# A change to a kernel

A Trainium2 kernel in Tile for eight cores. Each change is traced through the code before it is run; then its result is given, and at the end why.

## The inputs

From the reference program:

~~~python
kernel_name = 'mk_adj_preln_d4_adj_256_d86bb6'
~~~

The reference program's inputs, by name, type and shape, before any split over the cores:

~~~text
x: bfloat16 [128, 64, 256]
adj: bfloat16 [64, 64]
L0_gnn_W1: bfloat16 [512, 256]
L0_gnn_b1: bfloat16 [512]
L0_gnn_g1: bfloat16 [512]
L0_gnn_be1: bfloat16 [512]
L0_gnn_W2: bfloat16 [256, 512]
L0_gnn_b2: bfloat16 [256]
L0_gnn_g2: bfloat16 [256]
L0_gnn_be2: bfloat16 [256]
L1_gnn_Wg0: bfloat16 [256, 256]
L1_gnn_bg0: bfloat16 [256]
L1_gnn_Wg1: bfloat16 [256, 256]
L1_gnn_bg1: bfloat16 [256]
L1_gnn_Wih: bfloat16 [4, 1024, 256]
L1_gnn_Whh: bfloat16 [4, 1024, 256]
L1_gnn_bih: bfloat16 [4, 1024]
L1_gnn_bhh: bfloat16 [4, 1024]
L2_gnn_Wqkv: bfloat16 [256, 768]
L2_gnn_Wo: bfloat16 [256, 256]
L3_gnn_W: bfloat16 [256, 768]
~~~

## The kernel

This version passes the check below.

~~~python
import ml_dtypes
import numpy as np
from concourse import mybir
from concourse.libnrt import PhysicalAddress
from concourse.replica_groups import get_dma_mask_from_physical, logical_to_physical_core_id
F32 = mybir.dt.float32
BF16 = mybir.dt.bfloat16
AF = mybir.ActivationFunctionType
OP = mybir.AluOpType
AX = mybir.AxisListType
EPS = 1e-5
NEG = -1e30
NCH = 4
TOK = 1024
TC_ = TOK // NCH
NB = TC_ // 64
NT = TC_ // 128
GROUPS = [list(range(8))]
GI, GF, GG, GO = 0, 1, 2, 3
ORDER = {1: (GF, GI, GG, GO), 2: (GF, GI, GG, GO), 3: (GF, GI, GG, GO), 4: (GF, GI, GO, GG)}
TILES = {p: [(gi, m) for gi in ORDER[p] for m in range(2)] for p in ORDER}
C_ID, C_IDH, C_NOTI, C_BLK, C_CD, C_CO, C_ID2, C_CAU, C_CAUT, C_E, C_ONES = 0, 128, 256, 384, 512, 640, 768, 832, 896, 960, 992
C_ALL = 994
def const_table():
    t = np.zeros((128, C_ALL), np.float32)
    eye = np.eye(128, dtype=np.float32)
    t[:, C_ID:C_ID + 128] = eye
    t[:, C_IDH:C_IDH + 128] = 0.5 * eye
    blk = np.kron(np.eye(2, dtype=np.float32), np.ones((64, 64), np.float32))
    t[:, C_NOTI:C_NOTI + 128] = 1.0 - eye
    t[:, C_BLK:C_BLK + 128] = blk
    t[:, C_CD:C_CD + 128] = eye - 1.0 / 256
    t[:, C_CO:C_CO + 128] = -1.0 / 256
    i = np.arange(128)[:, None] % 64
    j = np.arange(64)[None, :]
    t[:, C_ID2:C_ID2 + 64] = i == j
    t[:, C_CAU:C_CAU + 64] = np.where(j <= i, 0.0, NEG)
    t[:, C_CAUT:C_CAUT + 64] = np.where(j >= i, 0.0, NEG)
    for p in range(4):
        for n, (gi, m) in enumerate(TILES[p + 1]):
            mi = gi * 2 + m
            sc = 1.0 if gi == GG else 0.5
            t[p * 8 + mi, C_E + p * 8 + n] = sc
            t[32 + p * 8 + mi, C_E + p * 8 + n] = sc
    t[:, C_ONES] = 1.0
    t[:, C_ONES + 1] = 1.0 / 256
    return t.astype(ml_dtypes.bfloat16)
def input_shard_spec():
    return {"x": (("core_a", "core_b", "hbm"), None, None)}
def kernel(tc, ins, outs):
    nc = tc.nc
    out = outs[0]
    V, S, G, PE, SP = nc.vector, nc.scalar, nc.gpsimd, nc.tensor, nc.sync
    import contextlib
    with contextlib.ExitStack() as es:
        cp = es.enter_context(tc.tile_pool(name="const", bufs=1))
        pw = es.enter_context(tc.tile_pool(name="wraw", bufs=1))
        sm = es.enter_context(tc.tile_pool(name="small", bufs=4))
        pp = es.enter_context(tc.psum_pool(name="ps", bufs=4))
        es_a = es.enter_context(contextlib.ExitStack())
        pa = es_a.enter_context(tc.tile_pool(name="pha", bufs=1))
        def C(shape, dt, name):
            return cp.tile(shape, dt, name=name)
        def A(shape, dt, name):
            return pa.tile(shape, dt, name=name)
        def W(shape, dt, name):
            return pw.tile(shape, dt, name=name)
        psel = [("ps0", "ps1")]
        pcnt = [0]
        def PS(tags=None):
            tags = tags or psel[0]
            pcnt[0] += 1
            return pp.tile([128, 512], F32, name="ps", tag=tags[pcnt[0] % len(tags)], bufs=2)
        ctab = nc.inline_tensor(const_table(), name="ctab")
        cst = C([128, C_ALL], BF16, "cst")
        G.dma_start(out=cst[:, 0:C_NOTI + 128], in_=ctab[:, 0:C_NOTI + 128])
        x_sb = A([128, 8, 256], BF16, "x_sb")
        xf = ins["x"].rearrange("b n d -> (b n) d").rearrange("(t p) d -> p t d", p=128)
        for i in range(4):
            SP.dma_start(out=x_sb[:, 2 * i:2 * i + 2, :], in_=xf[:, 2 * i:2 * i + 2, :])
        an = C([128, 128], BF16, "an")
        V.memset(an[:], 0.0)
        S.dma_start(out=an[0:64, 0:64], in_=ins["adj"][:, :])
        S.dma_start(out=an[64:128, 64:128], in_=ins["adj"][:, :])
        w1_sb = A([128, 4, 256], BF16, "w1_sb")
        S.dma_start(out=w1_sb[:], in_=ins["L0_gnn_W1"].rearrange("(m p) d -> p m d", p=128))
        w2_sb = A([128, 2, 512], BF16, "w2_sb")
        S.dma_start(out=w2_sb[:], in_=ins["L0_gnn_W2"].rearrange("(m p) d -> p m d", p=128))
        rows = C([128, 128], BF16, "rows")
        G.memset(rows[:], 0.0)
        mhalf = C([128, 8], F32, "mhalf")
        G.memset(mhalf[:], -0.5)
        SP.dma_start(out=rows[64:68, :], in_=ins["L0_gnn_g1"].rearrange("(m q) -> m q", q=128))
        SP.dma_start(out=rows[68:72, :], in_=ins["L0_gnn_be1"].rearrange("(m q) -> m q", q=128))
        SP.dma_start(out=rows[72:74, :], in_=ins["L0_gnn_g2"].rearrange("(m q) -> m q", q=128))
        SP.dma_start(out=rows[74:76, :], in_=ins["L0_gnn_be2"].rearrange("(m q) -> m q", q=128))
        SP.dma_start(out=rows[0:32, :], in_=ins["L1_gnn_bih"].rearrange("a (m q) -> (a m) q", q=128))
        SP.dma_start(out=rows[32:64, :], in_=ins["L1_gnn_bhh"].rearrange("a (m q) -> (a m) q", q=128))
        SP.dma_start(out=cst[:, C_BLK:C_ALL], in_=ctab[:, C_BLK:C_ALL])
        wraw = {}
        gate = [None]
        def gated(t):
            if gate[0] is not None:
                with tc.issue_after(gate[0].ins):
                    V.memset(t[:, 0, 0:1], 0.0)
        def load_lstm(p):
            both = W([128, 2, 8, 256], BF16, "wraw%d" % p) if p else W([128, 1, 8, 256], BF16, "wraw0")
            t = both[:, 0]
            gated(t)
            SP.dma_start(out=t[:], in_=ins["L1_gnn_Wih"][p].rearrange("(m q) d -> q m d", q=128))
            wraw[(p, 0)] = t
            if p > 0:
                t = both[:, 1]
                gated(t)
                SP.dma_start(out=t[:], in_=ins["L1_gnn_Whh"][p].rearrange("(m q) d -> q m d", q=128))
                wraw[(p, 1)] = t
        load_lstm(0)
        wg = []
        for i in range(2):
            t = C([128, 2, 256], BF16, "wg%d" % i)
            SP.dma_start(out=t[:], in_=ins["L1_gnn_Wg%d" % i].rearrange("(k p) d -> p k d", p=128))
            wg.append(t)
        bgb = C([128, 512], BF16, "bgb")
        for i in range(2):
            SP.dma_start(out=bgb[:, i * 256:(i + 1) * 256], in_=ins["L1_gnn_bg%d" % i].rearrange("(a d) -> a d", a=1).broadcast_to([128, 256]))
        load_lstm(1)
        load_lstm(2)
        ident = cst[:, C_ID:C_ID + 128]
        identh = cst[:, C_IDH:C_IDH + 128]
        blk1 = cst[:, C_BLK:C_BLK + 128]
        cdiag = cst[:, C_CD:C_CD + 128]
        coff = cst[:, C_CO:C_CO + 128]
        id2 = cst[:, C_ID2:C_ID2 + 64]
        ones_col = cst[:, C_ONES + 1:C_ONES + 2]
        adjT = C([128, 128], BF16, "adjT")
        dsum = C([128, 1], F32, "dsum")
        junk = C([128, 128], BF16, "djunk")
        deg = C([128, 1], F32, "deg")
        dinv = C([128, 1], F32, "dinv")
        ddi = C([128, 128], BF16, "ddi")
        ahT = C([128, 128], BF16, "ahT")
        dps = PS()
        PE.matmul(dps[:, 0:128], lhsT=an[:], rhs=ident, start=True, stop=True)
        V.scalar_tensor_tensor(junk[:], an[:], 1.0, cst[:, C_NOTI:C_NOTI + 128], op0=OP.mult, op1=OP.mult, accum_out=dsum[:])
        V.tensor_scalar(adjT[:], dps[:, 0:128], 1.0, 0.0, op0=OP.mult, op1=OP.add, accum_out=deg[:])
        V.scalar_tensor_tensor(deg[:], deg[:], 1.0, dsum[:], op0=OP.add, op1=OP.add)
        G.tensor_tensor(dinv[:], deg[:], mhalf[:, 0:1], op=OP.pow)
        ddi_i = V.tensor_scalar_mul(ddi[:], ident, dinv[:])
        dps2 = PS()
        PE.matmul(dps2[:, 0:128], lhsT=an[:], rhs=ddi[:], start=True, stop=False)
        dps2_i = PE.matmul(dps2[:, 0:128], lhsT=ident, rhs=ddi[:], start=False, stop=True)
        with tc.high_priority(offset=60):
            V.tensor_scalar_mul(ahT[:], dps2[:, 0:128], dinv[:])
        def wtrans(dst_slices, srcs, scale=None, eng=None, halves=()):
            ps = PS(("ps2", "ps3"))
            n = len(srcs)
            for i, s in enumerate(srcs):
                PE.matmul(ps[:, i * 128:(i + 1) * 128], lhsT=s, rhs=identh if i in halves else ident, start=True, stop=True)
            if scale is None:
                if eng is S:
                    S.copy(dst_slices, ps[:, :n * 128])
                else:
                    V.tensor_copy(dst_slices, ps[:, :n * 128])
            else:
                if eng is S:
                    S.activation(dst_slices, ps[:, :n * 128], AF.Copy, scale=scale)
                else:
                    V.tensor_scalar_mul(dst_slices, ps[:, :n * 128], scale)
        st = C([128, 8, 6], F32, "ln0_st")
        mv = C([128, 8, 2], F32, "ln0_mv")
        ve = C([128, 8], F32, "ln0_ve")
        rs0 = C([128, 8], F32, "ln0_rs")
        nm0 = C([128, 8], F32, "ln0_nm")
        agg = A([128, 2, TOK], BF16, "agg")
        with tc.high_priority(offset=60):
            w1T = A([128, 2, 512], BF16, "w1T")
            for k in range(2):
                wtrans(w1T[:, k, :], [w1_sb[:, m, k * 128:(k + 1) * 128] for m in range(4)], eng=S)
        y1 = A([128, 4, TOK], BF16, "y1")
        st1 = C([128, 4, 2, 6], F32, "st1")
        y1mm = [None, None]
        hts, ats = [], []
        for half in range(2):
            sl = slice(half * 4, half * 4 + 4)
            with tc.issue_after(ddi_i.ins) if half else contextlib.nullcontext():
                for t in range(half * 4, half * 4 + 4):
                    V.bn_stats(st[:, t, :], x_sb[:, t, :])
                    V.bn_aggr(mv[:, t, :], st[:, t, :])
            V.tensor_scalar_mul(nm0[:, sl], mv[:, sl, 0], -1.0)
            G.tensor_scalar_add(ve[:, sl], mv[:, sl, 1], EPS)
            pow0 = G.tensor_tensor(rs0[:, sl], ve[:, sl], mhalf[:, 0:4], op=OP.pow)
            for t in range(half * 4, half * 4 + 4):
                h = pa.tile([128, 256], BF16, name="h0", tag="h0", bufs=8)
                if t % 2 == 0:
                    V.tensor_scalar(h[:], x_sb[:, t, :], mv[:, t, 0:1], 0.0, op0=OP.subtract, op1=OP.max)
                else:
                    S.activation(h[:], x_sb[:, t, :], AF.Relu, bias=nm0[:, t:t + 1])
                hts.append(h)
            for t in range(half * 4, half * 4 + 4):
                a = pa.tile([128, 128], BF16, name="at", tag="at", bufs=8)
                V.tensor_scalar_mul(a[:], ahT[:], rs0[:, t:t + 1])
                ats.append(a)
            for k in range(2):
                ps = PS()
                for i, t in enumerate(range(half * 4, half * 4 + 4)):
                    PE.matmul(ps[:, i * 128:(i + 1) * 128], lhsT=hts[t][:, k * 128:(k + 1) * 128],
                              rhs=ats[t][:], start=True, stop=True)
                S.copy(agg[:, k, half * 512:(half + 1) * 512], ps[:])
            for m in range(4):
                ps = PS()
                for k in range(2):
                    y1mm[half] = PE.matmul(ps[:], lhsT=w1T[:, k, m * 128:(m + 1) * 128],
                              rhs=agg[:, k, half * 512:(half + 1) * 512], start=(k == 0), stop=(k == 1))
                V.bn_stats(st1[:, m, half, :], ps[:])
                S.copy(y1[:, m, half * 512:(half + 1) * 512], ps[:])
        with tc.issue_after(y1mm[0].ins):
            w2T = A([128, 4, 256], BF16, "w2T")
            for kk in range(2):
                wtrans(w2T[:, 2 * kk:2 * kk + 2, :].rearrange("p k f -> p (k f)"),
                       [w2_sb[:, m, k * 128:(k + 1) * 128] for k in (2 * kk, 2 * kk + 1) for m in range(2)], eng=S)
        m2 = C([128, 64], BF16, "m2")
        m2T = C([128, 64], BF16, "m2T")
        m3 = C([128, 64], BF16, "m3")
        m3T = C([128, 64], BF16, "m3T")
        with tc.issue_after(pow0.ins):
            for hf in range(2):
                ph = slice(64 * hf, 64 * hf + 64)
                G.tensor_add(m2[ph, :], cst[ph, C_CAU:C_CAU + 64], an[ph, ph])
                G.tensor_add(m2T[ph, :], cst[ph, C_CAUT:C_CAUT + 64], adjT[ph, ph])
                G.tensor_scalar(m3[ph, :], an[ph, ph], 0.0, NEG, op0=OP.is_equal, op1=OP.mult)
                G.tensor_scalar(m3T[ph, :], adjT[ph, ph], 0.0, NEG, op0=OP.is_equal, op1=OP.mult)
        cols = C([128, 76], F32, "cols")
        ps = PS()
        PE.matmul(ps[:, 0:76], lhsT=rows[:, :], rhs=cst[:, 0:76], start=True, stop=True)
        S.copy(cols[:], ps[:, 0:76])
        g1c, be1c, g2c, be2c = cols[:, 64:68], cols[:, 68:72], cols[:, 72:74], cols[:, 74:76]
        lb = C([128, 32], F32, "lstm_b")
        G.tensor_add(lb[:], cols[:, 0:32], cols[:, 32:64])
        lbv = lb.rearrange("p (a g m) -> p a g m", a=4, g=4) if False else lb[:].rearrange("p (a g m) -> p a g m", a=4, g=4)
        for gi in (0, 1, 3):
            G.tensor_scalar_mul(lbv[:, :, gi, :], lbv[:, :, gi, :], 0.5)
        def exchange(loc, shape, name):
            n = shape[0] * shape[1] * shape[2]
            every = C([128, 8] + list(shape), F32, name)
            ev = every[:].rearrange("p r a b c -> p r (a b c)")
            lc = loc[:].rearrange("p a b c -> p (a b c)")
            with tc.collective(replica_groups=GROUPS, shared_outs=[ev], sems=1) as cc:
                (recv,) = cc.sems
                inc = cc.remote_dma_broadcast_einops(ev, lc, remote_sem=recv, repeat="R p f -> S p R f")
                cc.wait_inc(recv, inc, acquire=[ev])
            return every
        last_aggr = [None]
        def bn_coef(every, nm, g, b, name):
            bmv = C([128, nm, 2], F32, name + "_mv")
            brs = C([128, nm], F32, name + "_rs")
            for m0 in range(0, nm, 2):
                for m in range(m0, m0 + 2):
                    last_aggr[0] = V.bn_aggr(bmv[:, m, :], every[:, :, m, :, :])
                V.tensor_scalar_add(brs[:, m0:m0 + 2], bmv[:, m0:m0 + 2, 1], EPS)
                G.tensor_tensor(brs[:, m0:m0 + 2], brs[:, m0:m0 + 2], mhalf[:, 0:2], op=OP.pow)
            sc = C([128, nm], F32, name + "_sc")
            V.tensor_mul(sc[:], brs[:], g)
            tmp = C([128, nm], F32, name + "_tmp")
            V.tensor_mul(tmp[:], bmv[:, :, 0], sc[:])
            sh = C([128, nm], F32, name + "_sh")
            V.tensor_sub(sh[:], b, tmp[:])
            return sc, sh
        ev1 = exchange(st1, (4, 2, 6), "ev1")
        xT = C([128, 2, TOK], BF16, "xT")
        with tc.issue_after(y1mm[0].ins):
            for k in range(2):
                for half in range(2):
                    ps = PS(("ps2", "ps3"))
                    for i in range(4):
                        PE.matmul(ps[:, i * 128:(i + 1) * 128], lhsT=x_sb[:, half * 4 + i, k * 128:(k + 1) * 128],
                                  rhs=ident, start=True, stop=True)
                    S.copy(xT[:, k, half * 512:(half + 1) * 512], ps[:])
        wT = {}
        cnt = [0]
        def lstm_w(p, s, ks, eng):
            if (p, s) not in wT:
                wT[(p, s)] = C([128, 2, 8, 128], BF16, "wT%d%d" % (p, s))
            dst = wT[(p, s)]
            for k in ks:
                for mm in range(2):
                    if p == 0 and mm == 0:
                        ms = (0, 1)
                    else:
                        ms = (4 * mm, 4 * mm + 1, 4 * mm + 2, 4 * mm + 3)
                    wtrans(dst[:, k, ms[0]:ms[-1] + 1, :].rearrange("p m f -> p (m f)"),
                           [wraw[(p, s)][:, m, k * 128:(k + 1) * 128] for m in ms],
                           eng=eng, halves=[i for i, m in enumerate(ms) if m // 2 != GG])
        lstm_w(0, 0, (0, 1), V)
        for sd in range(2):
            lstm_w(1, sd, (1,), S)
        lstm_w(2, 0, (0, 1), S)
        sc1, sh1 = bn_coef(ev1, 4, g1c, be1c, "bn1")
        gate[0] = last_aggr[0]
        load_lstm(3)
        wqkv = W([128, 2, 768], BF16, "wqkv")
        gated(wqkv)
        SP.dma_start(out=wqkv[:], in_=ins["L2_gnn_Wqkv"].rearrange("(k p) d -> p k d", p=128))
        wo = W([128, 2, 256], BF16, "wo")
        gated(wo)
        SP.dma_start(out=wo[:], in_=ins["L2_gnn_Wo"].rearrange("(k p) d -> p k d", p=128))
        w3 = C([128, 2, 768], BF16, "w3")
        gated(w3)
        SP.dma_start(out=w3[:], in_=ins["L3_gnn_W"].rearrange("(k p) d -> p k d", p=128))
        h1 = A([128, 4, TOK], BF16, "h1")
        for half in range(2):
            hs = slice(half * 512, (half + 1) * 512)
            for m in range(4):
                if m % 2 == 0:
                    V.tensor_scalar(h1[:, m, hs], y1[:, m, hs], sc1[:, m:m + 1], sh1[:, m:m + 1], op0=OP.mult, op1=OP.add)
                    lastv = V.tensor_scalar_max(h1[:, m, hs], h1[:, m, hs], 0.0)
                else:
                    lasts = S.activation(h1[:, m, hs], y1[:, m, hs], AF.Relu, bias=sh1[:, m:m + 1], scale=sc1[:, m:m + 1])
        y2 = C([128, 2, TOK], BF16, "y2")
        st2 = C([128, 2, 2, 6], F32, "st2")
        for half in range(2):
            for m in range(2):
                ps = PS()
                for k in range(4):
                    PE.matmul(ps[:], lhsT=w2T[:, k, m * 128:(m + 1) * 128],
                              rhs=h1[:, k, half * 512:(half + 1) * 512], start=(k == 0), stop=(k == 3))
                V.bn_stats(st2[:, m, half, :], ps[:])
                lasts2 = S.copy(y2[:, m, half * 512:(half + 1) * 512], ps[:])
        with tc.issue_after(lastv.ins), tc.high_priority(offset=-4000):
            for sd in range(2):
                lstm_w(1, sd, (0,), V)
        ev2 = exchange(st2, (2, 2, 6), "ev2")
        with tc.issue_after(lasts2.ins):
            lstm_w(2, 1, (0, 1), S)
            lstm_w(3, 0, (0, 1), S)
            lstm_w(3, 1, (0, 1), S)
        Mw = C([128, 2, 256], BF16, "Mw")
        Wvo = C([128, 2, 256], BF16, "Wvo")
        wqT = W([128, 2, 256], BF16, "wqT")
        wkT = W([128, 2, 256], BF16, "wkT")
        wvT = W([128, 2, 256], BF16, "wvT")
        def fold_weights(after):
            with tc.issue_after(after.ins):
                for i, (dst, scl) in enumerate(((wqT, 1.0 / 16), (wkT, None), (wvT, None))):
                    wtrans(dst[:].rearrange("p k f -> p (k f)"),
                           [wqkv[:, e, i * 256 + c * 128:i * 256 + (c + 1) * 128] for c in range(2) for e in range(2)],
                           scale=scl, eng=V)
                for dst, l, r in ((Mw, wqT, wkT), (Wvo, wvT, wo)):
                    ps = PS(("ps2", "ps3"))
                    for e in range(2):
                        for c in range(2):
                            PE.matmul(ps[:, e * 256:(e + 1) * 256], lhsT=l[:, c, e * 128:(e + 1) * 128], rhs=r[:, c, :],
                                      start=(c == 0), stop=(c == 1))
                    V.tensor_copy(dst[:].rearrange("p k f -> p (k f)"), ps[:])
        v2e = C([128, 8, 2, 258], BF16, "v2e")
        v3e = C([128, 8, 2, 4, 66], BF16, "v3e")
        kex = C([128, 2, 16, 2, 64], BF16, "kex")
        def fill_buffers(after):
            with tc.issue_after(after.ins):
                G.memset(v2e[:].rearrange("p a b c -> p (a b c)").bitcast(F32), 0.0)
                G.memset(v2e[0:64, :, 0, 256:257], 1.0)
                G.memset(v2e[64:128, :, 1, 256:257], 1.0)
                G.memset(kex[:].rearrange("p a b c d -> p (a b c d)").bitcast(F32), 0.0)
                G.memset(v3e[:].rearrange("p a b c d -> p (a b c d)").bitcast(F32), 0.0)
                G.memset(v3e[0:64, :, 0, :, 64:65], 1.0)
                G.memset(v3e[64:128, :, 1, :, 64:65], 1.0)
        sc2, sh2 = bn_coef(ev2, 2, g2c, be2c, "bn2")
        es_a.close()
        wk = es.enter_context(tc.tile_pool(name="work", bufs=3, reuse_waits="tile"))
        x1T = wk.tile([128, 2, TOK], BF16, name="x1T", bufs=1)
        last_mm = [None]
        last_pow = [None]
        def stage_gcn(c):
            cs = slice(c * TC_, (c + 1) * TC_)
            def B(name):
                return wk.tile([128, 2, 256], BF16, name=name, tag="big%d" % c, bufs=6)
            def flat(t):
                return t[:].rearrange("p a b -> p (a b)")
            for k in range(2):
                V.tensor_scalar(x1T[:, k, cs], y2[:, k, cs], sc2[:, k:k + 1], sh2[:, k:k + 1], op0=OP.mult, op1=OP.add)
            V.tensor_add(x1T[:, :, cs], x1T[:, :, cs], xT[:, :, cs])
            r, sq = B("r1"), B("sq1")
            ps = PS()
            for m in range(2):
                for k in range(2):
                    PE.matmul(ps[:, m * TC_:(m + 1) * TC_], lhsT=(cdiag if k == m else coff), rhs=x1T[:, k, cs], start=(k == 0), stop=(k == 1))
            S.activation(flat(sq), ps[:], AF.Square)
            V.tensor_scalar_max(flat(r), ps[:], 0.0)
            psv = PS()
            for t in range(NT):
                for k in range(2):
                    PE.matmul(psv[:, t:t + 1], lhsT=sq[:, k, t * 128:(t + 1) * 128], rhs=ones_col, start=(k == 0), stop=(k == 1))
            ve1 = sm.tile([128, NT], F32, name="ve1", tag="ve%d" % c)
            V.tensor_scalar_add(ve1[:], psv[:, 0:NT], EPS)
            rs1 = sm.tile([128, NT], F32, name="rs1", tag="rs%d" % c)
            pow1 = last_pow[0] = G.tensor_tensor(rs1[:], ve1[:], mhalf[:, 0:NT], op=OP.pow)
            if c == 1:
                fill_buffers(pow1)
            cur = r
            for li in range(2):
                u = B("u")
                ps = PS()
                for t in range(NT):
                    for k in range(2):
                        PE.matmul(ps[:, t * 256:(t + 1) * 256], lhsT=cur[:, k, t * 128:(t + 1) * 128], rhs=wg[li][:, k, :],
                                  start=(k == 0), stop=(k == 1))
                if li == 0:
                    for t in range(NT):
                        V.scalar_tensor_tensor(u[:, t, :], ps[:, t * 256:(t + 1) * 256], rs1[:, t:t + 1], bgb[:, 0:256], op0=OP.mult, op1=OP.add)
                else:
                    V.tensor_add(u[:], ps[:].rearrange("p (t f) -> p t f", t=NT), bgb[:, 256:512].unsqueeze(1).broadcast_to([128, NT, 256]))
                nxt = B("gh") if li == 0 else wk.tile([128, 2, TC_], BF16, name="hfin", tag="hfin%d" % c, bufs=1)
                ps = PS()
                for k in range(2):
                    for t in range(NT):
                        last_mm[0] = PE.matmul(ps[:, k * TC_ + t * 128:k * TC_ + (t + 1) * 128], lhsT=u[:, t, k * 128:(k + 1) * 128], rhs=adjT[:], start=True, stop=True)
                S.activation(flat(nxt), ps[:], AF.Relu)
                cur = nxt
            return cur
        def stage_lstm(c, h):
            hv = h[:].rearrange("p k (b n) -> p k b n", b=NB)
            for p in range(1, 5):
                nw = 64 // p
                N = NB * nw
                wi = wT[(p - 1, 0)]
                wh = wT.get((p - 1, 1))
                cap = min(512 // N, 8)
                tl = TILES[p]
                hprev = None
                cprev = None
                for t in range(p):
                    psel[0] = ("ps%d" % c,)
                    merged = p > 1 and (t == 0 or p > 2)
                    tiles = [n for n in range(8) if t > 0 or tl[n][0] != GF]
                    slot = {n: i for i, n in enumerate(tiles)}
                    if p == 1:
                        xin = [h[:, k, :] for k in range(2)]
                    else:
                        xin = [hv[:, k, :, t:t + p * (nw - 1) + 1:p] for k in range(2)]
                    g_sb = wk.tile([128, len(tiles), N], BF16, name="g", tag="g%d" % c, bufs=1)
                    banks = [tiles[i:i + cap] for i in range(0, len(tiles), cap)]
                    pss = {}
                    def xpart(bi):
                        ps = PS()
                        pss[bi] = ps
                        bk = banks[bi]
                        first = True
                        if merged:
                            e0 = C_E + (p - 1) * 8
                            PE.matmul(ps[:, 0:len(bk) * N].rearrange("q (a w) -> q a w", w=N), lhsT=rows[:],
                                      rhs=cst[:, e0 + bk[0]:e0 + bk[-1] + 1].unsqueeze(2).broadcast_to([128, len(bk), N]),
                                      start=True, stop=False, skip_group_check=True)
                            first = False
                        for i, n in enumerate(bk):
                            mi = tl[n][0] * 2 + tl[n][1]
                            pv = ps[:, i * N:(i + 1) * N]
                            if p > 1:
                                pv = pv.rearrange("q (b w) -> q b w", b=NB)
                            for k in range(2):
                                PE.matmul(pv, lhsT=wi[:, k, mi, :], rhs=xin[k], start=first, stop=(t == 0 and k == 1), skip_group_check=True)
                                first = False
                    def hpart(bi):
                        ps = pss[bi]
                        bk = banks[bi]
                        if t > 0:
                            for i, n in enumerate(bk):
                                mi = tl[n][0] * 2 + tl[n][1]
                                for k in range(2):
                                    PE.matmul(ps[:, i * N:(i + 1) * N], lhsT=wh[:, k, mi, :], rhs=hprev[:, k, :], start=False, stop=(k == 1), skip_group_check=True)
                        if merged:
                            S.activation(g_sb[:, slot[bk[0]]:slot[bk[0]] + len(bk), :].rearrange("q a w -> q (a w)"), ps[:, 0:len(bk) * N], AF.Tanh)
                        else:
                            for i, n in enumerate(bk):
                                mi = tl[n][0] * 2 + tl[n][1]
                                S.activation(g_sb[:, slot[n], :], ps[:, i * N:(i + 1) * N], AF.Tanh, bias=lb[:, (p - 1) * 8 + mi:(p - 1) * 8 + mi + 1])
                    if p > 1:
                        for bi in range(len(banks)):
                            xpart(bi)
                        for bi in range(len(banks)):
                            hpart(bi)
                    else:
                        for bi in range(len(banks)):
                            xpart(bi)
                            hpart(bi)
                    def G_(gi):
                        o = slot[tl.index((gi, 0))]
                        return g_sb[:, o:o + 2, :]
                    def fix(ap):
                        V.tensor_scalar(ap, ap, 0.5, 0.5, op0=OP.mult, op1=OP.add)
                    cn = wk.tile([128, 2, N], BF16, name="cn", tag="cn%d" % c, bufs=2)
                    if t > 0:
                        fc = wk.tile([128, 2, N], BF16, name="fc", tag="fc%d" % c, bufs=1)
                        if p >= 2:
                            fix(g_sb[:, 0:6 if p == 4 else 4, :])
                            V.tensor_mul(fc[:], G_(GF), cprev[:])
                        else:
                            fix(G_(GF))
                            V.tensor_mul(fc[:], G_(GF), cprev[:])
                            fix(G_(GI))
                        V.tensor_mul(cn[:], G_(GI), G_(GG))
                        V.tensor_add(cn[:], cn[:], fc[:])
                    else:
                        if p == 4:
                            fix(g_sb[:, 0:4, :])
                        else:
                            fix(G_(GI))
                        V.tensor_mul(cn[:], G_(GI), G_(GG))
                    th = wk.tile([128, 2, N], BF16, name="th", tag="th%d" % c, bufs=1)
                    S.activation(th[:], cn[:], AF.Tanh)
                    if p != 4:
                        fix(G_(GO))
                    cprev = cn
                    if t == p - 1:
                        if p == 1:
                            V.tensor_mul(h[:], G_(GO), th[:])
                        else:
                            for k in range(2):
                                V.tensor_mul(hv[:, k, :, t:t + p * (nw - 1) + 1:p],
                                             G_(GO)[:, k, :].rearrange("q (b w) -> q b w", b=NB),
                                             th[:, k, :].rearrange("q (b w) -> q b w", b=NB))
                    else:
                        hn = wk.tile([128, 2, N], BF16, name="hn", tag="hn%d" % c, bufs=2)
                        V.tensor_mul(hn[:], G_(GO), th[:])
                        hprev = hn
                    yield 1
        UT = 2
        UTOK = 256
        UB = 4
        par = [0]
        def UL(shape, name):
            if name in ("x2", "lr", "hT", "qT", "x3", "q3", "dm8", "pt8"):
                return wk.tile(shape, BF16, name=name, tag="big%d" % par[0], bufs=6)
            return wk.tile(shape, BF16, name=name, tag="u%d_%s" % (par[0], name), bufs=1)
        def SL(shape, dt, name):
            return sm.tile(shape, dt, name=name, tag="u%d_%s" % (par[0], name), bufs=2)
        def ln_tok(xt):
            st_ = SL([128, UT, 6], F32, "lst")
            mv_ = SL([128, UT, 2], F32, "lmv")
            r = UL([128, UT, 256], "lr")
            rs_ = SL([128, UT], F32, "lrs")
            for t in range(UT):
                V.bn_stats(st_[:, t, :], xt[:, t, :])
            for t in range(UT):
                V.bn_aggr(mv_[:, t, :], st_[:, t, :])
            G.tensor_scalar_add(rs_[:], mv_[:, :, 1], EPS)
            G.tensor_tensor(rs_[:], rs_[:], mhalf[:, 0:UT], op=OP.pow)
            for t in range(UT):
                V.tensor_scalar(r[:, t, :], xt[:, t, :], mv_[:, t, 0:1], rs_[:, t:t + 1], op0=OP.subtract, op1=OP.mult)
            yield
            hT = UL([128, 2, UTOK], "hT")
            ps = PS()
            for t in range(UT):
                for k in range(2):
                    PE.matmul(ps[:, k * UTOK + t * 128:k * UTOK + (t + 1) * 128], lhsT=r[:, t, k * 128:(k + 1) * 128], rhs=ident, start=True, stop=True)
            S.activation(hT[:].rearrange("p k j -> p (k j)"), ps[:], AF.Relu)
            return hT
        def proj(w, o0, hT):
            ps = PS()
            for m in range(2):
                for k in range(2):
                    PE.matmul(ps[:, m * UTOK:(m + 1) * UTOK], lhsT=w[:, k, o0 + m * 128:o0 + (m + 1) * 128], rhs=hT[:, k, :], start=(k == 0), stop=(k == 1))
            return ps
        def vproj(w, o0, hT):
            ps = PS()
            for j in range(UT):
                for k in range(2):
                    PE.matmul(ps[:, j * 256:(j + 1) * 256], lhsT=hT[:, k, j * 128:(j + 1) * 128], rhs=w[:, k, o0:o0 + 256], start=(k == 0), stop=(k == 1))
            return ps
        def softmax_T(sps, blocks, pst):
            mx = SL([128, blocks], BF16, "mx%d" % blocks)
            V.tensor_reduce(mx[:], sps[:, 0:blocks * 64].rearrange("p (a j) -> p a j", j=64), axis=AX.X, op=OP.max, negate=True)
            dm = UL([128, blocks, 64], "dm%d" % blocks)
            V.tensor_mul(dm[:], id2.unsqueeze(1).broadcast_to([128, blocks, 64]), mx[:].unsqueeze(2).broadcast_to([128, blocks, 64]))
            yield
            PE.matmul(pst[:, 0:blocks * 64], lhsT=blk1, rhs=dm[:].rearrange("p a j -> p (a j)"), start=False, stop=True, skip_group_check=True)
            pt = UL([128, blocks, 64], "pt%d" % blocks)
            S.activation(pt[:].rearrange("p a j -> p (a j)"), pst[:, 0:blocks * 64], AF.Exp)
            return pt
        def stage_attn2(u, h):
            sl = u
            t0 = 0
            g0 = u * UTOK
            x2 = UL([128, UT, 256], "x2")
            ps = PS()
            first = True
            for src, o in ((x1T, g0), (h, t0)):
                for j in range(UT):
                    for k in range(2):
                        PE.matmul(ps[:, j * 256 + k * 128:j * 256 + (k + 1) * 128], lhsT=src[:, k, o + j * 128:o + (j + 1) * 128],
                                  rhs=ident, start=first, stop=(src is h), skip_group_check=True)
                        first = False
            S.copy(x2[:].rearrange("p t f -> p (t f)"), ps[:])
            yield
            hT = yield from ln_tok(x2)
            yield
            ps = proj(Mw, 0, hT)
            qT = UL([128, 2, UTOK], "qT")
            S.copy(qT[:].rearrange("p k j -> p (k j)"), ps[:])
            yield
            ps = vproj(Wvo, 0, hT)
            psv = ps[:].rearrange("p (t f) -> p t f", t=2)
            S.copy(v2e[0:64, 2 * sl:2 * sl + 2, 0, 0:256], psv[0:64])
            S.copy(v2e[64:128, 2 * sl:2 * sl + 2, 1, 0:256], psv[64:128])
            yield
            psS, psT = PS(), PS()
            for ps, msk in ((psS, m2), (psT, m2T)):
                for hf in range(2):
                    PE.matmul(ps[64 * hf:64 * hf + 64, 0:UT * 64].rearrange("p (a j) -> p a j", j=64), lhsT=ident[:, 64 * hf:64 * hf + 64],
                              rhs=msk[:].unsqueeze(1).broadcast_to([128, UT, 64]), start=True, stop=False, skip_group_check=True)
            for dst, lt, rt in ((psS, qT, hT), (psT, hT, qT)):
                for pr in range(UT):
                    for k in range(2):
                        for hf in range(2):
                            bs = slice((2 * pr + hf) * 64, (2 * pr + hf + 1) * 64)
                            PE.matmul(dst[64 * hf:64 * hf + 64, pr * 64:(pr + 1) * 64], lhsT=lt[:, k, bs], rhs=rt[:, k, bs],
                                      start=False, stop=(k == 1 and dst is psS), skip_group_check=True)
            yield
            pt = yield from softmax_T(psS, UT, psT)
            x3 = UL([128, UT, 256], "x3")
            yield
            for t in range(UT):
                ps = PS()
                for hf in range(2):
                    PE.matmul(ps[64 * hf:64 * hf + 64, 0:257], lhsT=pt[:, t, :], rhs=v2e[:, 2 * sl + t, hf, 0:257], start=True, stop=True)
                rc = SL([128, 1], F32, "rc2")
                V.reciprocal(rc[:], ps[:, 256:257])
                V.scalar_tensor_tensor(x3[:, t, :], ps[:, 0:256], rc[:], x2[:, t, :], op0=OP.mult, op1=OP.add)
            return x3
        def stage_attn3(u, x3, of):
            sl = u
            hT = yield from ln_tok(x3)
            yield
            ps = proj(w3, 0, hT)
            q3 = UL([128, 2, UTOK], "q3")
            S.activation(q3[:].rearrange("p k j -> p (k j)"), ps[:], AF.Copy, scale=0.125)
            yield
            ps = proj(w3, 256, hT)
            psv = ps[:].rearrange("p (m b j) -> p m b j", m=2, j=64)
            S.copy(kex[0:64, :, sl * UB:(sl + 1) * UB, 0, :], psv[0:64])
            V.tensor_copy(kex[64:128, :, sl * UB:(sl + 1) * UB, 1, :], psv[64:128])
            yield
            ps = vproj(w3, 512, hT)
            psv = ps[:].rearrange("p (t h d) -> p t h d", t=2, h=4)
            S.copy(v3e[0:64, 2 * sl:2 * sl + 2, 0, :, 0:64], psv[0:64])
            S.copy(v3e[64:128, 2 * sl:2 * sl + 2, 1, :, 0:64], psv[64:128])
            yield
            psS, psT = PS(), PS()
            for ps, msk in ((psS, m3), (psT, m3T)):
                for hf in range(2):
                    PE.matmul(ps[64 * hf:64 * hf + 64, :].rearrange("p (a j) -> p a j", j=64), lhsT=ident[:, 64 * hf:64 * hf + 64],
                              rhs=msk[:].unsqueeze(1).broadcast_to([128, 8, 64]), start=True, stop=False, skip_group_check=True)
            for j in range(UT):
                for m in range(2):
                    for hf in range(2):
                        b = j * 2 + hf
                        bs = slice(b * 64, (b + 1) * 64)
                        o0 = j * 256 + m * 128
                        PE.matmul(psS[64 * hf:64 * hf + 64, o0:o0 + 128], lhsT=q3[:, m, bs], rhs=kex[:, m, sl * UB + b, :, :].rearrange("p a j -> p (a j)"),
                                  start=False, stop=True, skip_group_check=True)
            for j in range(UT):
                for m in range(2):
                    for h2 in range(2):
                        for hf in range(2):
                            b = j * 2 + hf
                            bs = slice(b * 64, (b + 1) * 64)
                            o0 = j * 256 + m * 128 + h2 * 64
                            PE.matmul(psT[64 * hf:64 * hf + 64, o0:o0 + 64], lhsT=kex[:, m, sl * UB + b, h2, :], rhs=q3[:, m, bs],
                                      start=False, stop=False, skip_group_check=True)
            yield
            pt = yield from softmax_T(psS, 8, psT)
            yield
            for t in range(UT):
                ps = PS()
                for h in range(4):
                    for hf in range(2):
                        PE.matmul(ps[64 * hf:64 * hf + 64, h * 66:h * 66 + 65], lhsT=pt[:, t * 4 + h, :], rhs=v3e[:, 2 * sl + t, hf, h, 0:65],
                                  start=True, stop=True)
                psv = ps[:, 0:264].rearrange("p (h d) -> p h d", h=4)
                rc = SL([128, 4], F32, "rc3")
                V.reciprocal(rc[:], psv[:, :, 64])
                y3 = UL([128, 4, 64], "y3")
                V.tensor_mul(y3[:], psv[:, :, 0:64], rc[:].unsqueeze(2).broadcast_to([128, 4, 64]))
                (G if u < 2 else V).tensor_add(of[:, t, :], y3[:].rearrange("p h d -> p (h d)"), x3[:, t, :])
        def stage_out(u, of):
            src = of[:].rearrange("p t f -> p (t f)")
            dst = recvs[u]
            for arm in tc.SwitchCoreId([mybir.EngineType.Pool]):
                base = arm.logical - arm.logical % 8
                phys = [logical_to_physical_core_id(base + r, arm.node_id_4) for r in range(8)]
                to = PhysicalAddress.from_phys(phys[0], node_id=arm.node_id_4)
                masks = [get_dma_mask_from_physical(q, phys[0]) for q in phys]
                rank = arm.logical % 8
                cc.remote_dma(dst[:, rank, :], src, remote_sem=cc.sems[u], pid=to.pnc, routing_id=arm.pa.rid, dma_engine_mask=masks[rank])
                if rank == 0:
                    cc.wait_inc(cc.sems[u], sum(bin(m).count("1") for m in masks), acquire=[dst[:]])
            ov = out.rearrange("b n d -> (b n) d").rearrange("(r u t p) d -> u p r t d", r=8, u=4, p=128)
            for r in range(8):
                (SP if r % 2 else S if u == 3 else SP).dma_start(out=ov[u, :, r], in_=dst[:, r, :].rearrange("p (t d) -> p t d", d=256))
        def unit(u):
            x3 = yield from stage_attn2(u, hs[u])
            yield "mid"
            of = UL([128, UT, 256], "of")
            yield from stage_attn3(u, x3, of)
            ofs[u] = of
        ofs = {}
        gens = {}
        def half(u):
            psel[0] = ("ps%d" % u,)
            par[0] = u
            gen = gens.setdefault(u, unit(u))
            while next(gen, "mid") != "mid":
                pass
        hs = []
        for c in range(NCH):
            psel[0] = ("ps%d" % c,)
            hs.append(stage_gcn(c))
            if c == 0:
                first_gcn = last_mm[0]
        fold_weights(first_gcn)
        lags = (0, 1, 2, 3)
        gens_l = [stage_lstm(c, hs[c]) for c in range(NCH)]
        for r in range(10 + max(lags)):
            for c in range(NCH):
                if 0 <= r - lags[c] < 10:
                    next(gens_l[c])
        recvs = [wk.tile([128, 8, UT * 256], BF16, name="recv%d" % u, bufs=1) if u < 2 else
                 pw.tile([128, 8, UT * 256], BF16, name="recv%d" % u, tag="wraw%d" % (u - 1), bufs=1) for u in range(4)]
        with tc.issue_after(last_pow[0].ins):
            for t in recvs:
                G.memset(t[:].rearrange("p a b -> p (a b)").bitcast(F32), 0.0)
        cc = es.enter_context(tc.collective(replica_groups=GROUPS, shared_outs=[t[:] for t in recvs], sems=4))
        half(0)
        half(1)
        half(2)
        half(3)
        half(0)
        half(1)
        half(2)
        stage_out(0, ofs[0])
        half(3)
        stage_out(1, ofs[1])
        stage_out(2, ofs[2])
        stage_out(3, ofs[3])
~~~

## The check

Each version is built for the chip and then run in the instruction-level simulator with its race detector on. The run must end, and the outputs must be finite and agree with the reference within bounds. A version can fail by a data race, a semaphore race, a deadlock, NaN or inf, wrong values, a read of memory that it has not written, or a refusal by the build. The simulator fills memory that was never written with NaN and refuses most reads of bytes that still belong to an earlier tile. Tile gives a tile its slot at its first write; tiles of one tag take their slots in the order in which the code first writes them, while other ready work may be reordered; a deadlock over slots is found when the kernel is built.

## Change 1, to the kernel above

~~~diff
--- before.py
+++ after.py
@@ -220,15 +220,14 @@
                        [w2_sb[:, m, k * 128:(k + 1) * 128] for k in (2 * kk, 2 * kk + 1) for m in range(2)], eng=S)
         m2 = C([128, 64], BF16, "m2")
         m2T = C([128, 64], BF16, "m2T")
-        m3 = C([128, 64], BF16, "m3")
-        m3T = C([128, 64], BF16, "m3T")
+        m3 = C([128, 2, 64], BF16, "m3")
         with tc.issue_after(pow0.ins):
             for hf in range(2):
                 ph = slice(64 * hf, 64 * hf + 64)
                 G.tensor_add(m2[ph, :], cst[ph, C_CAU:C_CAU + 64], an[ph, ph])
                 G.tensor_add(m2T[ph, :], cst[ph, C_CAUT:C_CAUT + 64], adjT[ph, ph])
-                G.tensor_scalar(m3[ph, :], an[ph, ph], 0.0, NEG, op0=OP.is_equal, op1=OP.mult)
-                G.tensor_scalar(m3T[ph, :], adjT[ph, ph], 0.0, NEG, op0=OP.is_equal, op1=OP.mult)
+                G.tensor_scalar(m3[ph, 0, :], an[ph, ph], 0.0, NEG, op0=OP.is_equal, op1=OP.mult)
+                G.tensor_scalar(m3[ph, 1, :], adjT[ph, ph], 0.0, NEG, op0=OP.is_equal, op1=OP.mult)
         cols = C([128, 76], F32, "cols")
         ps = PS()
         PE.matmul(ps[:, 0:76], lhsT=rows[:, :], rhs=cst[:, 0:76], start=True, stop=True)
@@ -353,13 +352,11 @@
                     V.tensor_copy(dst[:].rearrange("p k f -> p (k f)"), ps[:])
         v2e = C([128, 8, 2, 258], BF16, "v2e")
         v3e = C([128, 8, 2, 4, 66], BF16, "v3e")
-        kex = C([128, 2, 16, 2, 64], BF16, "kex")
         def fill_buffers(after):
             with tc.issue_after(after.ins):
                 G.memset(v2e[:].rearrange("p a b c -> p (a b c)").bitcast(F32), 0.0)
                 G.memset(v2e[0:64, :, 0, 256:257], 1.0)
                 G.memset(v2e[64:128, :, 1, 256:257], 1.0)
-                G.memset(kex[:].rearrange("p a b c d -> p (a b c d)").bitcast(F32), 0.0)
                 G.memset(v3e[:].rearrange("p a b c d -> p (a b c d)").bitcast(F32), 0.0)
                 G.memset(v3e[0:64, :, 0, :, 64:65], 1.0)
                 G.memset(v3e[64:128, :, 1, :, 64:65], 1.0)
@@ -527,8 +524,8 @@
         UB = 4
         par = [0]
         def UL(shape, name):
-            if name in ("x2", "lr", "hT", "qT", "x3", "q3", "dm8", "pt8"):
-                return wk.tile(shape, BF16, name=name, tag="big%d" % par[0], bufs=6)
+            if name in ("x2", "lr", "hT", "qT", "x3", "q3", "k3", "dm8", "pt8"):
+                return wk.tile(shape, BF16, name=name, tag="big%d" % par[0], bufs=7)
             return wk.tile(shape, BF16, name=name, tag="u%d_%s" % (par[0], name), bufs=1)
         def SL(shape, dt, name):
             return sm.tile(shape, dt, name=name, tag="u%d_%s" % (par[0], name), bufs=2)
@@ -634,45 +631,42 @@
             S.activation(q3[:].rearrange("p k j -> p (k j)"), ps[:], AF.Copy, scale=0.125)
             yield
             ps = proj(w3, 256, hT)
-            psv = ps[:].rearrange("p (m b j) -> p m b j", m=2, j=64)
-            S.copy(kex[0:64, :, sl * UB:(sl + 1) * UB, 0, :], psv[0:64])
-            V.tensor_copy(kex[64:128, :, sl * UB:(sl + 1) * UB, 1, :], psv[64:128])
+            k3 = UL([128, 2, UTOK], "k3")
+            S.copy(k3[:].rearrange("p k j -> p (k j)"), ps[:])
             yield
             ps = vproj(w3, 512, hT)
             psv = ps[:].rearrange("p (t h d) -> p t h d", t=2, h=4)
             S.copy(v3e[0:64, 2 * sl:2 * sl + 2, 0, :, 0:64], psv[0:64])
             S.copy(v3e[64:128, 2 * sl:2 * sl + 2, 1, :, 0:64], psv[64:128])
             yield
-            psS, psT = PS(), PS()
-            for ps, msk in ((psS, m3), (psT, m3T)):
-                for hf in range(2):
-                    PE.matmul(ps[64 * hf:64 * hf + 64, :].rearrange("p (a j) -> p a j", j=64), lhsT=ident[:, 64 * hf:64 * hf + 64],
-                              rhs=msk[:].unsqueeze(1).broadcast_to([128, 8, 64]), start=True, stop=False, skip_group_check=True)
-            for j in range(UT):
-                for m in range(2):
+            pss = [PS()[:].rearrange("p (s a j) -> p s a j", s=2, j=64) for _ in range(2)]
+            for ps in pss:
+                PE.matmul(ps, lhsT=ident, rhs=m3[:].unsqueeze(2).broadcast_to([128, 2, 4, 64]), start=True, stop=False, skip_group_check=True)
+            for st, (lt, rt) in enumerate(((q3, k3), (k3, q3))):
+                for a in range(4):
                     for hf in range(2):
-                        b = j * 2 + hf
-                        bs = slice(b * 64, (b + 1) * 64)
-                        o0 = j * 256 + m * 128
-                        PE.matmul(psS[64 * hf:64 * hf + 64, o0:o0 + 128], lhsT=q3[:, m, bs], rhs=kex[:, m, sl * UB + b, :, :].rearrange("p a j -> p (a j)"),
-                                  start=False, stop=True, skip_group_check=True)
-            for j in range(UT):
-                for m in range(2):
-                    for h2 in range(2):
-                        for hf in range(2):
-                            b = j * 2 + hf
+                        b = (a // 2) * 2 + hf
+                        for par2 in range(2):
+                            rows_ = slice(64 * par2, 64 * par2 + 64)
                             bs = slice(b * 64, (b + 1) * 64)
-                            o0 = j * 256 + m * 128 + h2 * 64
-                            PE.matmul(psT[64 * hf:64 * hf + 64, o0:o0 + 64], lhsT=kex[:, m, sl * UB + b, h2, :], rhs=q3[:, m, bs],
-                                      start=False, stop=False, skip_group_check=True)
-            yield
-            pt = yield from softmax_T(psS, 8, psT)
+                            PE.matmul(pss[par2][64 * hf:64 * hf + 64, st, a, :], lhsT=lt[rows_, a % 2, bs], rhs=rt[rows_, a % 2, bs],
+                                      start=False, stop=(st == 0), skip_group_check=True)
+            yield
+            dm = UL([128, 2, 4, 64], "dm8")
+            pt = UL([128, 2, 4, 64], "pt8")
+            mx = SL([128, 2, 4], BF16, "mx8")
+            for par2 in range(2):
+                V.tensor_reduce(mx[:, par2, :], pss[par2][:, 0], axis=AX.X, op=OP.max, negate=True)
+                V.tensor_mul(dm[:, par2], id2.unsqueeze(1).broadcast_to([128, 4, 64]), mx[:, par2, :].unsqueeze(2).broadcast_to([128, 4, 64]))
+            for par2 in range(2):
+                PE.matmul(pss[par2][:, 1], lhsT=blk1, rhs=dm[:, par2], start=False, stop=True, skip_group_check=True)
+                S.activation(pt[:, par2], pss[par2][:, 1], AF.Exp)
             yield
             for t in range(UT):
                 ps = PS()
                 for h in range(4):
                     for hf in range(2):
-                        PE.matmul(ps[64 * hf:64 * hf + 64, h * 66:h * 66 + 65], lhsT=pt[:, t * 4 + h, :], rhs=v3e[:, 2 * sl + t, hf, h, 0:65],
+                        PE.matmul(ps[64 * hf:64 * hf + 64, h * 66:h * 66 + 65], lhsT=pt[:, h % 2, t * 2 + h // 2, :], rhs=v3e[:, 2 * sl + t, hf, h, 0:65],
                                   start=True, stop=True)
                 psv = ps[:, 0:264].rearrange("p (h d) -> p h d", h=4)
                 rc = SL([128, 4], F32, "rc3")
~~~

### Trace

1. The hunks in order.
- Masks: `m3` becomes [128, 2, 64], with plane 0 the old `m3` and plane 1 the old `m3T`. GpSimd writers only.
- `kex` ([128, 2, 16, 2, 64] BF16, pool "const") and its memset go.
- `UL`: `"k3"` joins the names under tag `big%d`, and `bufs=6` becomes `bufs=7`. `B` in `stage_gcn` keeps `bufs=6` on the same tag.
- `stage_attn3`, key projection: two copies into `kex` become one `S.copy` into `k3`.
- Scores: `psS`/`psT` become two banks `pss[0]`, `pss[1]`, each holding S in plane 0 and S-transposed in plane 1. The matmuls contract over 64 partitions.
- Softmax is inlined: `dm8`, `pt8`, `mx8` are split by `par2`.
- PV product: the `pt` index becomes `[:, h % 2, t * 2 + h // 2, :]`.

2. Masks. Plane 0 comes from `an[ph, ph]` and plane 1 from `adjT[ph, ph]`, for ph = 0:64 and 64:128, so all 128 partitions × 128 elements are written. Sources and operations are unchanged, GpSimd reads and writes SBUF only, and both planes are written before any read in program order. The bytes match the two old tiles: 128 + 128 = 256 per partition. No fault here.

3. `kex` removal. Its readers were the two score loops and its writers the memset and two copies; all are gone. The zeros in it selected the head half in a 128-row contraction. Do the new matmuls select the half themselves? `lt[rows_, a % 2, bs]` takes partitions 0:64 or 64:128 of both operands, so the zeros are no longer needed. `fill_buffers` keeps the `v2e` and `v3e` fills that PV needs.

4. Space. `kex` was 2·16·2·64·2 = 8192 bytes per partition. A seventh 1024-byte slot on four tags adds at most 4096. `mx8` stays at 16 bytes of data. Demand falls.

5. Slots of `big%d`. Order of first writes for one u: 0 r1, 1 sq1, 2 u, 3 gh, 4 u, 5 x2, 6 lr, 7 hT, 8 qT, 9 x3, 10 lr, 11 hT, 12 q3, 13 k3, 14 dm8, 15 pt8.
With seven slots in strict rotation, x3 (9) takes u's (2), k3 (13) takes the first lr's (6), dm8 takes the first hT's (7) and pt8 takes qT's (8). All those are last read in `stage_gcn` or `stage_attn2`, before the claim. x2 (5) is needed until x3 is computed, and its slot passes to q3 (12), claimed after x3 is complete. No cycle.

6. What if the tag held only six? In strict rotation pt8 (15) would claim x3's slot (9), while x3 is read by the final `tensor_add`, which needs pt8: a cycle. Allocation from a free pool would escape it: at pt8 only x3, q3, k3 and dm8 must be live, since the second hT ends with `vproj`. The printed lines do not say how a tag with two `bufs` values is resolved (6 in `B`, 7 in `UL`). The larger count, or a free pool, works; a refusal or first-count rotation would not. This stays an open risk, not a finding.

7. Key projection. `proj(w3, 256, hT)` fills ps[:, 0:512] as (m, token), and k3 flat is [2, 256] in the same order. ScalarE reads PSUM and writes bf16 to SBUF, which is legal. All of k3 is written before PE reads it.

8. Banks. `psel[0]` is `("ps%d" % u,)`, one tag with `bufs=2`; both `PS()` calls take its two slots, first written in order by the mask matmuls. Earlier tiles (`proj`, `vproj`) are freed by their copies. The next `PS()` in the t loop waits for the exp on `pss[0]`, which needs nothing later. No cycle.

9. Mask matmul: `ident` is 128×128 and the rhs is [128, 2, 4, 64] with step 0 on the third axis, 512 columns, exactly one bank. `start=True` clears all four quadrants of the bank and every element gets its mask. Later matmuls use `start=False` and accumulate onto set bits. Three free dimensions fit the 4-D layout.

10. Row tiles. Contractions of 64 rows start at partition 0 or 64 and outputs start at 0 or 64, all legal tile positions. The Trainium skill's PSUM page warns that different row tiles may not write one bank at once, and Tile leaves that pair to queue order. Do par2=0 and par2=1 meet in a bank?
Trip st=0, a=0, hf=0: par2=0 writes `pss[0]`, par2=1 writes `pss[1]`. Middle trip st=0, a=3, hf=1 and last trip st=1, a=3, hf=1: same split, since the bank is indexed by par2 itself. The rows-0:64 tile never touches `pss[1]`. Within a bank, hf selects column tiles on disjoint quadrants, which the page allows. The mask and `blk1` matmuls use all rows, so they are not a disjoint row tile beside another, and TensorE matmuls complete in program order. Closed by `pss[par2]`.

11. Values. Head h = 2m + h2, with m the 128-feature chunk and h2 the partition half. Here a = 2j + m, `a % 2` = m, `a // 2` = j, b = 2j + hf. For a=1, hf=0, par2=1: tokens 0:64, features 192:256, head 3. For a=3, hf=1, par2=0: b=3, tokens 192:256, head 2. Plane 0 is q·k (rows queries), plane 1 k·q (rows keys), matching the mask planes.

12. Softmax. `mx[:, par2, :]` reduces plane 0 over keys and negates. `dm[:, par2]` puts it on the diagonal of each 64 block, and `blk1` sums over the 64-row half, so plane 1 column j gets minus the maximum of query j. The reduce reads [128, 4, 64] of PSUM as its only PSUM input; the multiply reads SBUF only. All of `dm` and `pt` gets written.
Could DVE read `pss[0]` while PE writes it? `blk1` on bank par2 needs `dm[:, par2]`, which follows the reduce of that bank; the st=1 matmuls precede the reduce in program order, and Tile serializes two engines on one bank. Plane 1 has no `stop` yet when plane 0 is read; the PSUM page says `last_mm` has no effect and a synchronised partial read is allowed, and these matmuls carry `skip_group_check=True`.

13. PV: for t=0, h=3 the index is par2=1, a=1, head 3; for t=1, h=2 it is par2=0, a=3, head 2. Both agree with step 11. The lhsT is [128, 64] and `v3e` has zeros in the other half. The local `st`, `pss` and `h` shadow outer names harmlessly, and dropping one bare `yield` does not affect `half`, which looks only for "mid".

14. Weighing. The riskiest new access is the pair of 64-row tiles running together, closed by writing `pss[par2]`. The remaining doubt is the 6-against-7 `bufs` on one tag (step 6), which the printed lines do not turn into a failure. The forecast is that the version passes; should it fail, a refusal or a slot deadlock at build is likeliest.

Verdict before the run: it passes the check (chance of passing: 75 in 100).

### Result

The version was refused by the build.

~~~text
AssertionError: In a pool, same tags must have the same bufs, align_bytes and offset, but bufs 7 != 6 or align_bytes 32 != 32 or offset None != None for big0
~~~

## Trying a fix

Step 6 left this open as a risk. In the message, 7 is the count that the changed `UL` asks for on `big0`, and 6 is the count that `B` in `stage_gcn` already gave that tag. The align values, 32 and 32, and the offsets, None and None, agree.

~~~diff
--- before.py
+++ after.py
@@ -370,5 +370,5 @@
             cs = slice(c * TC_, (c + 1) * TC_)
             def B(name):
-                return wk.tile([128, 2, 256], BF16, name=name, tag="big%d" % c, bufs=6)
+                return wk.tile([128, 2, 256], BF16, name=name, tag="big%d" % c, bufs=7)
             def flat(t):
                 return t[:].rearrange("p a b -> p (a b)")
~~~

Both users of `big0` to `big3` now ask for seven slots, so the refusal goes. Four more slots of 1024 bytes cost 4096 bytes per partition, against the 8192 that `kex` gave back. With seven slots even the strict rotation assumed in step 5 makes no cycle: in it `pt8` follows `qT` and not the live `x3`. What remains is a fault behind the refusal, in the 64-row matmuls or the four-dimensional views; that seems unlikely. Chance of passing: 88 in 100.

The patched version passed the check.

The run confirms that the unequal counts were the only thing the check objected to; the patched version was not run on a chip. The patch cures the fault for the check and adds no order. It keeps the whole change and gives up only up to 4096 bytes per partition of what `kex` freed. A tag of its own for `k3`, with both helpers at 6, is another place to mend, untested here.

## Why change 1 failed

The rule that decides the case is stated by the message itself: within one pool, all tiles of a tag must carry the same `bufs`, `align_bytes` and `offset`; here only `bufs` differs. The build compares the requests as they are made and does not merge them, so `B("r1")` fixes the count for its tag before `UL` first asks, for `x2`. Before the change both helpers gave the same count, which protected the tag they share.

On a chip. The build refuses this version, so no program exists and nothing reaches a chip.

The trace in hindsight. Step 6 saw the two counts, "(6 in `B`, 7 in `UL`)", named a refusal as one outcome, and then left it "an open risk, not a finding", with the larger count and a free pool beside it. The printed `B`, untouched by the diff, showed the mismatch beforehand; that the build refuses it, and does not merge the counts, is what the message adds.

Step 5 took seven slots as given while `B` still asked for six, so its count of slots describes the patched version. Its order of first writes also swaps the first two: `S.activation(flat(sq), ...)` stands before `V.tensor_scalar_max(flat(r), ...)`, so sq1 is written before r1; in the strict rotation that the step assumes, the slots of x3, k3, dm8 and pt8 stay as the step gives them. In step 6, `q3` and `k3` need not be live at pt8, since the score matmuls, their last readers, precede the exp that first writes it. In step 13, `pss` shadows no outer name, because the only other `pss` is local to `stage_lstm`. Step 14 named a refusal or a slot deadlock as the likeliest failure but still forecast a pass. Step 4's byte sum holds.

To carry over. When a change edits `bufs` on a pool tag, find every other `tile()` call in that pool that forms the same tag string, through other helpers as well, and require the same `bufs`; the build refuses a disagreement. By the message, the same holds for `align_bytes` and `offset`.
